# A change to a kernel

A Trainium2 kernel in raw Bass. Each change is traced through the code before it is run; then its result is given, and at the end why.

## The inputs

From the reference program:

~~~python
kernel_name = 'mk_flamingo_gated_d4_seqx_r8_9f570c'
~~~

The reference program's inputs, by name, type and shape:

~~~text
x: float32 [4, 512, 128]
ctx_1024: float32 [4, 154, 128]
mask_BxS2_bf1: bool [4, 154]
g_xattn: float32 [4]
g_ffn: float32 [4]
L0_xattn_Wq: float32 [128, 128]
L0_xattn_Wk: float32 [128, 128]
L0_xattn_Wv: float32 [128, 128]
L0_xattn_Wo: float32 [128, 128]
L0_xattn_q_norm_w: float32 [8]
L0_xattn_k_norm_w: float32 [8]
L0_ffn_gate_w: float32 [128, 8]
L0_ffn_gate_b: float32 [8]
L0_ffn_w1: float32 [8, 128, 512]
L0_ffn_b1: float32 [8, 512]
L0_ffn_w2: float32 [8, 512, 128]
L0_ffn_b2: float32 [8, 128]
L1_xattn_Wq: float32 [128, 1024]
L1_xattn_bq: float32 [1024]
L1_xattn_Wk: float32 [128, 1024]
L1_xattn_bk: float32 [1024]
L1_xattn_Wv: float32 [128, 1024]
L1_xattn_bv: float32 [1024]
L1_xattn_Wo: float32 [1024, 128]
L1_xattn_bo: float32 [128]
L1_xattn_ln_gamma: float32 [128]
L1_xattn_ln_beta: float32 [128]
L1_ffn_gate_w: float32 [128, 8]
L1_ffn_gate_up_w: float32 [8, 128, 512]
L1_ffn_down_w: float32 [8, 256, 128]
L2_xattn_Wq: float32 [128, 128]
L2_xattn_bq: float32 [128]
L2_xattn_Wk: float32 [128, 128]
L2_xattn_bk: float32 [128]
L2_xattn_Wv: float32 [128, 128]
L2_xattn_bv: float32 [128]
L2_xattn_Wo: float32 [128, 128]
L2_xattn_bo: float32 [128]
L2_ffn_w_ln1: float32 [128]
L2_ffn_Wq: float32 [128, 1024]
L2_ffn_Wkva: float32 [128, 48]
L2_ffn_Wkvb: float32 [16, 512]
L2_ffn_Wo: float32 [1024, 128]
L2_ffn_w_ln2: float32 [128]
L2_ffn_Wgate: float32 [128, 8]
L2_ffn_expert_bias: float32 [8]
L2_ffn_Wg: float32 [8, 128, 64]
L2_ffn_Wu: float32 [8, 128, 64]
L2_ffn_Wd: float32 [8, 64, 128]
L2_ffn_sWg: float32 [1, 128, 64]
L2_ffn_sWu: float32 [1, 128, 64]
L2_ffn_sWd: float32 [1, 64, 128]
L3_xattn_wq: float32 [8, 8]
L3_xattn_bq: float32 [8]
L3_xattn_wk: float32 [8, 8]
L3_xattn_bk: float32 [8]
L3_xattn_wv: float32 [8, 8]
L3_xattn_bv: float32 [8]
L3_xattn_wo: float32 [128, 128]
L3_xattn_bo: float32 [128]
L3_ffn_gate_w: float32 [16, 128]
L3_ffn_w_gate_up: float32 [16, 128, 128]
L3_ffn_w_down: float32 [16, 64, 128]
L3_ffn_shared_w_gate: float32 [352, 128]
L3_ffn_shared_w_up: float32 [352, 128]
L3_ffn_shared_w_down: float32 [128, 352]
L3_ffn_shared_gate_w: float32 [1, 128]
~~~

## The kernel

This version passes the check below. Parts that the changes do not touch are left out, as marked.

~~~python
from contextlib import ExitStack
import concourse.bass as bass
from concourse import mybir
import numpy as np
F32 = mybir.dt.float32
BF16 = mybir.dt.bfloat16
U8 = mybir.dt.uint8
ALU = mybir.AluOpType
ACT = mybir.ActivationFunctionType
X_AXIS = mybir.AxisListType.X
P = 128
D = 128
B = 4
SEQ = 512
QT = SEQ // P
# ... lines 16 to 174 left out
def wide_attention(core, L, w, gate, loaded, n_loads, late_loads, slots_out, slots_gate, grouped):
# ... lines 176 to 186 left out
    back = [nc.alloc_semaphore(f"{L}_back{b}") for b in range(B)]
    with ExitStack() as scope:
# ... lines 189 to 217 left out
        with nc.Block() as block:
            @block.sync
            def _(sp):
                sp.wait_ge(back[1], 16 * 2 * QT)
# ... lines 222 to 224 left out
            def _(pool):
                def fetch(b, k0, k1):
                    for k in range(k0, k1):
                        t, r = k // 2, k % 2
                        n = b * QT + t
                        nc.gpsimd.indirect_dma_start(out=results[b][:, k * D:(k + 1) * D], out_offset=None, in_=slots_out,
                                                     in_offset=bass.IndirectOffsetOnAxis(core.slot_of[:, r, n:n + 1], 0)).then_inc(back[b], 16)
# ... lines 232 to 504 left out
            def _(dve):
                v = Steps(dve, s["vec"], 0, 0)
                def summed(b):
                    dve.wait_ge(back[b], 16 * 2 * QT)
# ... lines 509 to 594 left out
                for n in range(NS + 5):
# ... lines 596 to 625 left out
                    if b == B - 1:
                        if g == 0:
                            grouped.spread(0)
# ... lines 629 to 666 left out
def narrow_attention(core, L, w, gate, kind, loaded, n_loads, late_loads=(), router=None, dispatch=None, pending=None):
# ... lines 668 to 685 left out
    with ExitStack() as scope:
# ... lines 687 to 747 left out
        with nc.Block() as block:
# ... lines 749 to 1219 left out
            def _(dve):
# ... lines 1221 to 1353 left out
                        nc.vector.tensor_tensor(oT[:, cols], ov[:, cols], rsum[:, cols], ALU.mult).then_inc(s["on"], 1)
# ... lines 1355 to 1406 left out
                for b in range(B):
# ... lines 1408 to 1424 left out
                    if dispatch and b >= B - 2:
                        dispatch.spread(b - B + 2)
# ... lines 1427 to 1431 left out
                    if router and b == B - 2:
                        router.spread(dve, v)
# ... lines 1434 to 1446 left out
class Router:
# ... lines 1448 to 1472 left out
    def spread(self, dve, v):
# ... lines 1474 to 1746 left out
class Dispatch:
    GROUPS = ((0, 8), (8, 12), (12, 16))
    HOSTED = 5
    def __init__(self, core, scope, L, w, loaded, n_loads, capacity, slots_in, zeroed):
# ... lines 1751 to 1754 left out
        self.s = {n: core.nc.alloc_semaphore(f"{L}_{n}") for n in (
            "const", "var", "sd", "xn", "xt_ps", "xt", "lg_ps", "lg", "cum", "gap", "rank_ps", "slot", "of", "spread")}
# ... lines 1757 to 1764 left out
        self.before = sb("before", [P, 3, E], BF16)
# ... lines 1766 to 1768 left out
        self.to = sb("to", [P, 2, NT], mybir.dt.uint32)
# ... lines 1770 to 1785 left out
    def spread(self, k):
# ... lines 1787 to 1896 left out
    def scatter(self, pool, k, rows, t0, t1):
# ... lines 1898 to 1901 left out
        for n in range(first + t0, first + t1):
            for r in range(2):
                pool.indirect_dma_start(out=self.slots_in, out_offset=bass.IndirectOffsetOnAxis(self.to[:, r, n:n + 1], 0),
                                        in_=rows[:, n - first, :], in_offset=None).then_inc(self.s["spread"], 16)
# ... lines 1906 to 1918 left out
def sparse_experts(dispatch, L, w, loaded, n_loads, b2, slots_out):
# ... lines 1920 to 1932 left out
    with ExitStack() as scope:
# ... lines 1934 to 1945 left out
        with nc.Block() as block:
            @block.sync
            def _(sp):
                sp.dma_start(b2b[:], b2.partition_broadcast(P)).then_inc(s["b2_in"], 16)
                sp.wait_ge(dispatch.s["spread"], 16 * 2 * NT)
# ... lines 1951 to 2020 left out
            def _(dve):
                v = Steps(dve, s["vec"], 0, 0)
                dispatch.spread(2)
# ... lines 2024 to 2052 left out
class Grouped:
    TILES = 23
    ROOM = 24
    def __init__(self, core, scope, L, w, loaded, n_loads, slots_in, zeroed):
# ... lines 2057 to 2059 left out
        self.s = {n: core.nc.alloc_semaphore(f"{L}_{n}") for n in (
            "const", "var", "sd", "xn", "xt_ps", "xt", "lg_ps", "lg", "cum", "gap", "rank_ps", "rank", "slot", "table", "spread")}
# ... lines 2062 to 2075 left out
        self.to = core.slot_of
# ... lines 2077 to 2096 left out
    def spread(self, k):
# ... lines 2098 to 2136 left out
        revb = self.rev[:].unsqueeze(1).to_broadcast([P, n, E])
        if r == 0:
            dve.wait_ge(s["const"], self.N_CONST)
            dve.wait_ge(s["lg_ps"], k + 1)
            nc.vector.tensor_copy(lg, self.core.psum[:, bank, 0:n * E].rearrange("p (t e) -> p t e", e=E)).then_inc(s["lg"], 1)
            dve.wait_ge(s["lg"], k + 1)
        src = lg2 if r else lg
        v.step(nc.vector.tensor_reduce(self.top[:, r, :], src, X_AXIS, ALU.max))
        v.done()
        v.step(nc.vector.tensor_tensor(eq, src, self.across(self.top[:, r, :]), ALU.is_equal))
        v.done()
        v.step(nc.vector.tensor_tensor(score, eq, revb, ALU.mult))
        v.done()
        v.step(nc.vector.tensor_reduce(self.pick[:], score, X_AXIS, ALU.max))
        v.done()
        v.step(nc.vector.tensor_tensor(self.oh[:, r], revb, self.across(self.pick[:]), ALU.is_equal))
        v.done()
        if r == 0:
            v.step(nc.vector.scalar_tensor_tensor(out=lg2, in0=self.oh[:, 0], scalar=-3e38, in1=lg, op0=ALU.mult, op1=ALU.add))
            v.done()
            return
        v.step(nc.vector.tensor_tensor(self.mask[:], self.oh[:, 0], self.oh[:, 1], ALU.add))
        v.done()
        v.step(nc.vector.tensor_reduce(eq[:, 0, :], self.mask[:].rearrange("p t e -> p e t"), X_AXIS, ALU.add))
        v.done()
        nc.vector.tensor_copy(self.picks[:], eq[:, 0, :]).then_inc(s["cum"], 1)
        nc.vector.tensor_tensor(self.gap[:, n * k:n * (k + 1)], self.top[:, 0, :], self.top[:, 1, :], ALU.subtract).then_inc(s["gap"], 1)
    def ranks(self, pe, k, bank):
        nc, E, n = self.nc, self.E, 2 * QT
        out = self.core.psum[:, bank, :]
        pe.wait_ge(self.s["cum"], k + 1)
        for t in range(n):
            own = out[:, t * E:(t + 1) * E]
            nc.tensor.matmul(own, self.tri[:], self.mask[:, t, :], start=True, stop=(t == 0))
            for j in range(t):
                nc.tensor.matmul(own, self.core.oneb[:], self.mask[:, j, :], start=False, stop=(j == t - 1))
        nc.tensor.matmul(out[:, n * E:(n + 1) * E], self.core.oneb[:], self.picks[:], start=True, stop=True).then_inc(self.s["rank_ps"], 1)
    def place(self, dve, v, k, bank):
        nc, s, E, n = self.nc, self.s, self.E, 2 * QT
        ranks = self.rank[:, 0:n * E].rearrange("p (t e) -> p t e", e=E)
        count = self.rank[:, n * E:(n + 1) * E]
        part = self.work[:, 0:n * E].rearrange("p (a b) -> p a b", b=E)
        chosen = self.work[:, 2 * n * E:4 * n * E].rearrange("p (r t e) -> p r t e", r=2, e=E)
        dve.wait_ge(s["rank_ps"], k + 1)
        dve.wait_ge(s["gap"], k + 1)
        nc.vector.tensor_copy(self.rank[:], self.core.psum[:, bank, 0:(n + 1) * E]).then_inc(s["rank"], 1)
        dve.wait_ge(s["rank"], k + 1)
        square = [P, E, E]
        v.step(nc.vector.tensor_tensor(part, count.unsqueeze(2).to_broadcast(square), self.step[:].unsqueeze(1).to_broadcast(square), ALU.is_gt))
        v.done()
        v.step(nc.vector.tensor_reduce(self.tiles[:], part, X_AXIS, ALU.add))
        v.done()
        v.step(nc.vector.tensor_tensor(part, self.low[:], self.tiles[:].unsqueeze(1).to_broadcast(square), ALU.mult))
        v.done()
        v.step(nc.vector.tensor_reduce(self.start[:], part, X_AXIS, ALU.add))
        v.done()
        v.step(nc.vector.tensor_scalar(self.first[:], self.start[:], float(P), -1.0, ALU.mult, ALU.add))
        v.done()
        v.step(nc.vector.tensor_tensor(ranks, ranks, self.first[:].unsqueeze(1).to_broadcast([P, n, E]), ALU.add))
        v.done()
        v.step(nc.vector.tensor_tensor(chosen, self.oh[:], ranks.unsqueeze(1).to_broadcast([P, 2, n, E]), ALU.mult))
        v.done()
        v.step(nc.vector.tensor_reduce(self.top[:], chosen, X_AXIS, ALU.add))
        v.done()
        nc.vector.tensor_copy(self.to[:, :, n * k:n * (k + 1)], self.top[:]).then_inc(s["slot"], 1)
    def table(self, dve, v, k):
        nc, E, R = self.nc, self.E, self.ROOM
        shape = [1, R, E]
        part = self.work[0:1, 0:R * E].rearrange("p (i e) -> p i e", e=E)
        own = self.rank[0:1, 0:R]
        dve.wait_ge(self.s["slot"], k + 1)
        v.step(nc.vector.tensor_tensor(part, self.order[0:1, :].unsqueeze(2).to_broadcast(shape), self.start[0:1, :].unsqueeze(1).to_broadcast(shape), ALU.is_ge))
        v.done()
        v.step(nc.vector.tensor_reduce(own, part, X_AXIS, ALU.add))
        v.done()
        nc.vector.tensor_scalar(self.of[:, k, :], own, -1.0, None, ALU.add).then_inc(self.s["table"], 1)
    def scatter(self, pool, k, rows, t0, t1):
        pool.wait_ge(self.zeroed, 16 * len(self.slots_in))
        pool.wait_ge(self.s["xn"], 2 * (k + 1))
        pool.wait_ge(self.s["slot"], k + 1)
# ... lines 2217 to 2222 stand in the diff
    pairs = got.rearrange("p (k d) -> p k d", d=D)
    own = core.slot_wt[:, b * QT:(b + 1) * QT, :].rearrange("p t r -> p (t r)")
    v.step(core.nc.vector.tensor_tensor(pairs, pairs, own.unsqueeze(2).to_broadcast([P, 2 * QT, D]), ALU.mult))
    v.done()
class Pending:
    def __init__(self, source, gate):
        self.source, self.gate = source, gate
def grouped_experts(grouped, L, w, gate, loaded, n_loads, slots_out):
    core, nc, slots_in = grouped.core, grouped.core.nc, grouped.slots_in
    psum, g = core.psum, grouped.s
    TILES, F = grouped.TILES, 256
    GROUPS, QUADS = 2, (grouped.TILES + 3) // 4
    STEPS = TILES + 3
    ADD_AT = (11, 12, 13, 19, 20, 21)
    TURN, UP, HT, Y, ROUTE = 0, (1, 2), (3, 4), (5, 6), 7
    s = {n: nc.alloc_semaphore(f"{L}_{n}") for n in (
        "vec", "th", "st_ps", "st", "up", "silu", "hid", "ht_ps", "ht", "down", "y", "summed")}
    rows_in = [nc.alloc_semaphore(f"{L}_rows_in{q}") for q in range(GROUPS * QUADS)]
    stored = [nc.alloc_semaphore(f"{L}_stored{q}") for q in range(GROUPS * QUADS)]
    back = [nc.alloc_semaphore(f"{L}_back{b}") for b in range(2)]
    def in_quad(q):
        return min(4, TILES - 4 * (q % QUADS))
    def quad_of(i):
        return i // TILES * QUADS + i % TILES // 4
    with ExitStack() as scope:
        def sb(name, shape, dt=F32):
            return scope.enter_context(nc.sbuf_tensor(f"{L}_{name}", shape, dt))
        xn = sb("xn", [P, 2, QT, D])
        xT = sb("xT", [P, 2, SEQ])
        xs = sb("xs", [P, GROUPS * QUADS, 4, D])
        xsT = sb("xsT", [P, 2, SEQ])
        sg = sb("sg", [P, 2, F])
        hid = sb("hid", [P, 3, F])
        hidT = sb("hidT", [P, 2, F])
        ys = sb("ys", [P, 3, 4, D])
        got = sb("got", [P, 2, 2 * QT * D])
        new = sb("new", [P, QT, D])
        parts = sb("parts", [P, QT, 6])
        mv = sb("mv", [P, QT, 2])
        wt = core.slot_wt
        with nc.Block() as block:
            @block.sync
            def _(sp):
                def loads(k):
                    sp.wait_ge(g["spread"], 16 * 4 * QT * (k + 1))
                    for q in range(k * QUADS, (k + 1) * QUADS):
                        r0 = (q % QUADS) * SEQ
                        m = in_quad(q)
                        sp.dma_start(xs[:, q, 0:m, :], slots_in[k][r0:r0 + m * P, :].rearrange("(t p) d -> p t d", p=P)).then_inc(rows_in[q], 16)
                def stores(k, q0, q1):
                    for q in range(k * QUADS + q0, k * QUADS + q1):
                        r0 = (q % QUADS) * SEQ
                        m = in_quad(q)
                        sp.wait_ge(s["y"], q + 1)
                        sp.dma_start(slots_out[k][r0:r0 + m * P, :].rearrange("(t p) d -> p t d", p=P), ys[:, q % 3, 0:m, :]).then_inc(stored[q], 16)
                loads(0)
                stores(0, 0, QUADS - 2)
                loads(1)
                stores(0, QUADS - 2, QUADS)
                stores(1, 0, QUADS)
                for q in range(QUADS, 2 * QUADS):
                    sp.wait_ge(stored[q], 16)
            @block.gpsimd
            def _(pool):
                grouped.scatter(nc.gpsimd, 1, xn[:].rearrange("p b t d -> p (b t) d"), 0, 2 * QT)
                for q in range(QUADS):
                    pool.wait_ge(stored[q], 16)
# ... lines 2290 to 2295 stand in the diff
            @block.tensor
            def _(pe):
                expert = {}
                def turn(q):
                    pe.wait_ge(rows_in[q], 16)
                    if q:
                        pe.wait_ge(s["st"], q)
                    for t in range(in_quad(q)):
                        last = nc.tensor.transpose(psum[:, TURN, t * P:(t + 1) * P], xs[:, q, t, :], core.ident[:])
                    last.then_inc(s["st_ps"], 1)
                def experts(k):
                    pe.wait_ge(g["table"], k + 1)
                    for x in range(TILES):
                        expert[k * TILES + x] = pe.value_load(grouped.of[0:1, k, x:x + 1], min_val=0, max_val=grouped.E - 1)
                def up(i):
                    q, t = quad_of(i), i % TILES % 4
                    if t == 0:
                        pe.wait_ge(s["st"], q + 1)
                    if i >= len(UP):
                        pe.wait_ge(s["hid"], i - len(UP) + 1)
                    nc.tensor.matmul(psum[:, UP[i % len(UP)], :], xsT[:, q % 2, t * P:(t + 1) * P],
                                     w["gu"][:, bass.ds(expert[i], 1), :].rearrange("p a f -> p (a f)"), start=True, stop=True).then_inc(s["up"], 1)
                def hiddenT(i):
                    pe.wait_ge(s["hid"], i + 1)
                    if i >= len(HT):
                        pe.wait_ge(s["ht"], i - len(HT) + 1)
                    for c in range(2):
                        last = nc.tensor.transpose(psum[:, HT[i % len(HT)], c * P:(c + 1) * P], hid[:, i % 3, c * P:(c + 1) * P], core.ident[:])
                    last.then_inc(s["ht_ps"], 1)
                def down(i):
                    q, t = quad_of(i), i % TILES % 4
                    pe.wait_ge(s["ht"], i + 1)
                    if t == 0 and q >= len(Y):
                        pe.wait_ge(s["y"], q - len(Y) + 1)
                    for c in range(2):
                        last = nc.tensor.matmul(psum[:, Y[q % len(Y)], t * P:(t + 1) * P], hidT[:, i % 2, c * P:(c + 1) * P],
                                                w["dn"][:, bass.ds(expert[i], 1), c, :].rearrange("p a d -> p (a d)"), start=(c == 0), stop=(c == 1))
                    last.then_inc(s["down"], 1)
                pe.wait_ge(loaded, 16 * n_loads)
                experts(0)
                turn(0)
                grouped.rowsT(pe, 2, xn[:, 0], ROUTE)
                grouped.rowsT(pe, 3, xn[:, 1], Y[1])
                for k in range(GROUPS):
                    if k:
                        experts(k)
                        turn(k * QUADS)
                    for x in range(STEPS):
                        i = k * TILES + x
                        if x < TILES:
                            up(i)
                        if x < TILES and x % 4 == 1 and x // 4 + 1 < QUADS:
                            turn(k * QUADS + x // 4 + 1)
                        if 0 <= x - 2 < TILES:
                            hiddenT(i - 2)
                        if 0 <= x - 3 < TILES:
                            down(i - 3)
                        if k == 0 and x == 1:
                            grouped.logits(pe, 1, [xT[:, 0], xT[:, 1]], ROUTE)
                        if k == 0 and x == 5:
                            pe.wait_ge(g["lg"], 2)
                            grouped.ranks(pe, 1, ROUTE)
            @block.scalar
            def _(act):
                def turned(q):
                    act.wait_ge(s["st_ps"], q + 1)
                    if q >= 2:
                        last = (q - 2) // QUADS * TILES + min((q - 2) % QUADS * 4 + 4, TILES)
                        act.wait_ge(s["up"], last)
                    m = in_quad(q) * P
                    nc.scalar.activation(xsT[:, q % 2, 0:m], psum[:, TURN, 0:m], ACT.Copy).then_inc(s["st"], 1)
                def silu(i):
                    act.wait_ge(s["up"], i + 1)
                    if i >= 2:
                        act.wait_ge(s["hid"], i - 1)
                    nc.scalar.activation(sg[:, i % 2, :], psum[:, UP[i % len(UP)], 0:F], ACT.Silu).then_inc(s["silu"], 1)
                def hidden_out(i):
                    act.wait_ge(s["ht_ps"], i + 1)
                    if i >= 2:
                        act.wait_ge(s["down"], i - 1)
# ... lines 2376 to 2395 left out
            def _(dve):
# ... lines 2397 to 2409 left out
                def added(b, part):
                    rows = new[:].rearrange("p t d -> p (t d)")
                    if part == 0:
                        dve.wait_ge(back[b], 16 * 2 * QT)
# ... lines 2414 to 2421 left out
                grouped.spread(1)
# ... lines 2423 to 2446 left out
def causal_attention(core, L, w, x1, loaded, n_loads, router):
# ... lines 2448 to 2472 left out
    with ExitStack() as scope:
# ... lines 2474 to 2527 left out
        with nc.Block() as block:
# ... lines 2529 to 2800 left out
            def _(dve):
# ... lines 2802 to 2875 left out
                for i in range(N + LAG + 3):
# ... lines 2877 to 2882 left out
                    if i == NEXT:
                        router.spread(dve, v)
# ... lines 2885 to 3146 left out
~~~

## The check

Each version is built for the chip and then run in the instruction-level simulator with its race detector on. The run must end, and the outputs must be finite and agree with the reference within bounds. A version can fail by a data race, a semaphore race, a deadlock, NaN or inf, wrong values, a read of memory that it has not written, or a refusal by the build. The simulator fills memory that was never written with NaN and refuses most reads of bytes that still belong to an earlier tile.

## Change 1, to the kernel above

~~~diff
--- before.py
+++ after.py
@@ -2217,6 +2217,9 @@
         for t in range(t0, t1):
             n = 2 * QT * k + t
             for r in range(2):
+                issued = 2 * n + r
+                if k and issued > 4 * QT + 1:
+                    pool.wait_ge(self.s["spread"], 16 * (issued - 1))
                 pool.indirect_dma_start(out=self.slots_in[k], out_offset=bass.IndirectOffsetOnAxis(self.to[:, r, n:n + 1], 0),
                                         in_=rows[:, t, :], in_offset=None).then_inc(self.s["spread"], 16)
 def weighted(core, v, got, b):
@@ -2290,6 +2293,8 @@
                 for b in range(2):
                     for x in range(2 * QT):
                         t, r = x // 2, x % 2
+                        if x >= 2:
+                            pool.wait_ge(back[b], 16 * (x - 1))
                         n = b * QT + t
                         nc.gpsimd.indirect_dma_start(out=got[:, b, x * D:(x + 1) * D], out_offset=None, in_=slots_out[0],
                                                      in_offset=bass.IndirectOffsetOnAxis(grouped.to[:, r, n:n + 1], 0)).then_inc(back[b], 16)
~~~

### Trace

1. Hunk one, `Grouped.scatter`: adds `issued = 2 * n + r` and, for `k` nonzero and `issued > 4 * QT + 1`, a Pool wait on `spread` at `16 * (issued - 1)`. Hunk two, the gather loop of `grouped_experts`: for `x >= 2`, a Pool wait on `back[b]` at `16 * (x - 1)`. No buffer, bank, shape or offset changes.

2. Scatter counts. QT is 4, so a group has t = 0..7 and r = 0..1, which is 16 DMAs, each adding 16. For k = 0 no wait is added and the group adds 256 in all. For k = 1, n runs 8..15 and `issued` 16..31. At 16 and 17 nothing is waited on. At 18 the threshold is 272, at 24 it is 368, at 31 it is 480. The total is 512, as `sp.wait_ge(g["spread"], 16 * 4 * QT * (k + 1))` expects for k = 1.

3. Can a scatter wait never be met? At `issued` = 18, the DMAs 0..17 have been issued and can deliver 288, above 272. At 31, 31 issued DMAs can deliver 496, above 480. The wait needs nothing later on the Pool queue, so no cycle arises.

4. Can group 0 still be in flight when group 1 starts? `scatter(..., 1, ...)` passes `pool.wait_ge(self.s["slot"], k + 1)`, that is 2. The increment in `place` needs `rank_ps` at 2, from `grouped.ranks(pe, 1, ROUTE)` at x == 5. TensorE reaches that after `turn(0)`, which waits `rows_in[0]`; that load follows `sp.wait_ge(g["spread"], 256)` in `loads(0)`. So `spread` holds exactly 256 before DMA 16 is issued, and the wait of `loads(0)` cannot borrow from group 1. That part is sound.

5. Which increments lift `spread` from 256 to 272? When the wait for `issued` = 18 runs, DMA 16 and DMA 17 are both outstanding, issued back to back with no wait between them. Each adds 16 to the same semaphore. DMA 16 alone can meet it, DMA 17 alone can, or a mixture of engine completions from both. The Trainium skill's page on DMA bandwidth and descriptors says a DMA's 16 counts come from engines finishing independently, that two DMAs in flight on one semaphore can fill each other's count, and that DMAs through one engine are not ordered. Being on one Pool queue therefore does not settle which one meets the wait.

6. Does the ambiguity persist? After 272 is seen, DMA 18 goes out while one of 16 and 17 may be outstanding. At `issued` = 19 the threshold is 288, with 19 DMAs issued (304 possible): again any of the outstanding ones can supply it. At 31, 480 out of a possible 496 leaves the same choice. Every added scatter wait is one DMA short of everything issued. The existing final wait, 512, is for the whole total and has no such choice.

7. Gather counts. For each b, x = 0..7, and `back[b]` ends at 128, as `dve.wait_ge(back[b], 16 * 2 * QT)` expects. At x = 2 the wait is 16 with DMAs 0 and 1 issued (32 possible); at x = 5 it is 64 with 80 possible; at x = 7 it is 96 with 112 possible. It can always be met, so no hang. At x = 2, DMA 0 or DMA 1 can supply the 16, the same ambiguity as in step 5. The two b values have separate semaphores, so they do not mix.

8. Does data depend on these waits? The gathers write disjoint slices `got[:, b, x * D:(x + 1) * D]`, and the scatters read separate rows of `xn`. Consumers keep the full-total waits, 512 and 128. Values stay right and no new memory race appears. The waits are Pool sequencer waits on existing semaphores; nothing illegal is added.

9. Weighing. Deadlock, values and unwritten reads close in steps 3, 7 and 8. What remains is fifteen-odd scatter waits and six gather waits per b, each satisfiable by different unordered increments. With the race detector on, the forecast is a semaphore race, first at the 272 threshold on `spread`. The doubt is whether the detector takes one Pool queue's DMA completions as ordered, which the printed lines do not show.

Verdict before the run: it fails with a semaphore race (chance of passing: 24 in 100).

### Result

The version failed with a semaphore race.

~~~text
SemaphoreRace: Pool (I-6317) waits for semaphore $139 L1f_spread >= 272, which can be met by Pool (I-6311) (incremented it to 272) and also by Pool (I-6314) (incremented it to 288): on hardware the wait may pass after either.
~~~

## Trying a fix

Step 5 found this fault. The waiter is the wait for `issued` = 18, threshold 272. I-6311 and I-6314 are scatters 16 and 17, and either can supply the 16 above 256. Steps 6 and 7 name the same slip at later scatters and in `back[b]`.

~~~diff
--- before.py
+++ after.py
@@ -2219,6 +2219,6 @@
             for r in range(2):
                 issued = 2 * n + r
-                if k and issued > 4 * QT + 1:
-                    pool.wait_ge(self.s["spread"], 16 * (issued - 1))
+                if k and r == 0 and issued > 4 * QT + 1:
+                    pool.wait_ge(self.s["spread"], 16 * issued)
                 pool.indirect_dma_start(out=self.slots_in[k], out_offset=bass.IndirectOffsetOnAxis(self.to[:, r, n:n + 1], 0),
                                         in_=rows[:, t, :], in_offset=None).then_inc(self.s["spread"], 16)
@@ -2294,6 +2294,6 @@
                     for x in range(2 * QT):
                         t, r = x // 2, x % 2
-                        if x >= 2:
-                            pool.wait_ge(back[b], 16 * (x - 1))
+                        if x >= 2 and r == 0:
+                            pool.wait_ge(back[b], 16 * x)
                         n = b * QT + t
                         nc.gpsimd.indirect_dma_start(out=got[:, b, x * D:(x + 1) * D], out_offset=None, in_=slots_out[0],
~~~

At `issued` = 18, 20, ..., 30 the wait asks for 288 to 480, the whole total issued so far. At `x` = 2, 4, 6 it asks for 32, 64, 96. Each needs every earlier DMA, and later ones follow the wait on Pool, so none can stand in. At most two stay in flight per group, as intended. The final 512 and 128 are unchanged and no cycle arises. The small risk is another fault hidden by the first. Chance of passing: 94 in 100.

The patched version passed the check.

The run confirms that full totals at `r == 0` satisfy the detector; the patched version was not run on a chip. The patch cures the fault and gives up the rolling overlap: each throttled pair drains before the next is issued. The forecast's "At most two stay in flight per group" is false for scatter group 0, which `if k and r == 0` leaves without throttling. The gather hunk was not tested alone.

## Why change 1 failed

A wait on a semaphore that several outstanding DMAs raise names a certain set of them when its threshold is the total of everything issued so far and later ones follow the wait, or when every increment it leaves out is ordered after those it counts. Here neither held. The message shows the case, and the Trainium skill's page on DMA agrees. Before the change, each printed wait on `spread` in `Grouped` and on `back[b]` asked for such a total: 256, 512 or 128.

On the printed lines only the checker objects. The added waits merely throttle, and the consumers still wait for 256, 512 and 128. A chip passing a wait early would lose throttling, not data (not run).

The trace in hindsight. Step 5 decided it. Step 9 is false in "fifteen-odd scatter waits": `issued` from 18 to 31 gives 14. Step 8 is false in "the scatters read separate rows of `xn`": `rows[:, t, :]` is read by both values of `r`; these are only reads, so its conclusion stands. Step 4 rests partly on left-out lines, since the call of `place` for group 1 is not printed; the message's count to 272 agrees with its 256. The result settles step 9's doubt for this wait: the detector does not take the increments of DMAs 16 and 17 on `spread` as ordered by their one Pool queue. The gather ambiguity of step 7 was not reported; the patched version no longer has it.

To carry over. When a wait is added to throttle DMAs that share one semaphore, compare its threshold with the sum of all increments issued so far: a threshold one DMA short, with two outstanding and nothing ordering their increments, can be met by either.
